# Two attention and mixture-of-experts layers over sixteen sequences of 256 tokens

A Trainium2 kernel in Tile, and a series of changes to it. Each change is traced through the code, then its result is given.

The kernel first records every operation in `Program`, where `add` derives predecessors from the regions that an operation reads, writes or shares. `order` then picks an issue order, `place` packs the SBUF buffers into shared `cell{k}` tiles, and `run` emits the instructions in that order. In layer 0 each sequence of 256 tokens is normalised, projected with high and low float32r parts, rotated, and transposed into `T1`, `KH` and `KL`. For each head, two score matmuls per query half feed a maximum on VectorE and an exponential on ScalarE whose row sums go to `den`, and the value products of four heads collect in `av`. The reciprocals of `den` are transposed, stored to a DRAM buffer of `rdd`, read back broadcast into `bcn` and multiplied with `av`.

## The inputs

The reference program's inputs, by name, type and shape:

~~~text
L0_attn_x: float32 [16, 256, 128]
L0_attn_Wq: float32 [1024, 128]
L0_attn_Wk: float32 [256, 128]
L0_attn_Wv: float32 [256, 128]
L0_attn_Wo: float32 [128, 1024]
L0_attn_qA: float32 [8, 128]
L0_attn_qB: float32 [1024, 8]
L0_attn_kA: float32 [8, 128]
L0_attn_kB: float32 [256, 8]
L0_attn_vA: float32 [8, 128]
L0_attn_vB: float32 [256, 8]
L0_attn_oA: float32 [8, 1024]
L0_attn_oB: float32 [128, 8]
L0_ffn_router_w: float32 [8, 128]
L0_ffn_router_b: float32 [8]
L0_ffn_lang_w: float32 [4, 128]
L0_ffn_lang_b: float32 [4]
L0_ffn_w1: float32 [8, 128, 512]
L0_ffn_b1: float32 [8, 512]
L0_ffn_w2: float32 [8, 512, 128]
L0_ffn_b2: float32 [8, 128]
L1_attn_W_qkv: float32 [128, 384]
L1_attn_b_qkv: float32 [384]
L1_attn_W_out: float32 [128, 128]
L1_attn_b_out: float32 [128]
L1_ffn_gw: float32 [128, 32]
L1_ffn_gb: float32 [32]
L1_ffn_w1: float32 [32, 128, 64]
L1_ffn_b1: float32 [32, 64]
L1_ffn_w3: float32 [32, 128, 64]
L1_ffn_b3: float32 [32, 64]
L1_ffn_w2: float32 [32, 64, 128]
L1_ffn_b2: float32 [32, 128]
L1_ffn_sw1: float32 [128, 128]
L1_ffn_sb1: float32 [128]
L1_ffn_sw3: float32 [128, 128]
L1_ffn_sb3: float32 [128]
L1_ffn_sw2: float32 [128, 128]
L1_ffn_sb2: float32 [128]
~~~

## The kernel

This version passes the check below. Parts that the changes do not touch are left out, as marked.

~~~python
import math
from contextlib import ExitStack
import concourse.bass as bass
import concourse.tile as tile
from concourse import mybir
from concourse.ap import dram_disjoint_views
from concourse._compat import with_exitstack
F32 = mybir.dt.float32
F32R = mybir.dt.float32r
BF16 = mybir.dt.bfloat16
I32 = mybir.dt.int32
U32 = mybir.dt.uint32
AF = mybir.ActivationFunctionType
ALU = mybir.AluOpType
AX = mybir.AxisListType
PSUM = bass.MemoryType.PSUM
SP = mybir.EngineType.SP
P = 128
NB = 16
NT = 32
T = NT * P
D = 128
EPS = 1e-5
HQ, HKV, HD = 16, 4, 64
E0, K0, F0, SL0 = 8, 2, 512, 256
W0 = 2 * F0 + 4 + D
H1, D1 = 16, 8
E1, K1, F1, SL1 = 32, 4, 64, 256
W1 = 4 * F1 + 1
GROUPS = ((0, 14), (14, 16))
WD = 2 * P + D + 2
def bc(ap, shape):
    return ap.to_broadcast(shape)
LAT = {"PE": 0.2, "ACT": 0.13, "DVE": 0.13, "POOL": 0.08, "SP": 2.3}
STICK = 8.0
TO = {"PE": 0.15, "POOL": 0.1, "SP": 0.6}
class View:
    def __init__(self, buf, chain, shape, dtype, region):
        self.buf, self.chain, self.shape = buf, chain, tuple(shape)
        self.dtype, self.region = dtype, region
    def _then(self, step, shape, dtype=None, region=None):
        return View(self.buf, self.chain + (step,), shape, dtype or self.dtype,
                    region or self.region)
    def __getitem__(self, idx):
        idx = idx if isinstance(idx, tuple) else (idx,)
        shape, axis, spans = [], 0, []
        for i in idx:
            if i is None:
                shape.append(1)
                continue
            n = self.shape[axis]
            if isinstance(i, int):
                spans.append((i, i + 1))
            else:
                lo, hi, st = i.indices(n)
                spans.append((lo, hi))
                shape.append((hi - lo + st - 1) // st)
            axis += 1
        shape += self.shape[axis:]
# ... lines 60 to 64 left out
    def rearrange(self, pat, **kw):
        left, right = (s.strip() for s in pat.split("->"))
        size, axis, tok = dict(kw), 0, left.replace("(", " ( ").replace(")", " ) ").split()
        k = 0
        while k < len(tok):
            n = self.shape[axis]
            if tok[k] == "(":
                e = tok.index(")", k)
                names = tok[k + 1:e]
                free = [m for m in names if m not in size]
                for m in names:
                    if m in size:
                        n //= size[m]
                for m in free:
                    size[m] = n
                k = e
            else:
                size[tok[k]] = n
            k += 1
            axis += 1
        shape, grp = [], None
        for m in right.replace("(", " ( ").replace(")", " ) ").split():
            if m == "(":
                grp = 1
            elif m == ")":
                shape.append(grp)
                grp = None
            elif grp is None:
                shape.append(size[m])
            else:
                grp *= size[m]
        return self._then(lambda a: a.rearrange(pat, **kw), shape)
    def bitcast(self, dt):
        return self._then(lambda a: a.bitcast(dt), self.shape, dt)
    def to_broadcast(self, shape):
        return self._then(lambda a: a.to_broadcast(shape), shape)
    def get(self):
        a = self.buf.get()
        for f in self.chain:
            a = f(a)
        return a
    def free(self):
        n = 1
        for s in self.shape[1:]:
            n *= s
        return n
class Buf:
    def __init__(self, tag, cap, psum, shape, dtype):
        self.tag, self.cap, self.psum, self.shape, self.dtype = tag, cap, psum, shape, dtype
        self.slot = None
        self.real, self.first, self.users = None, None, []
        self.acc = {"r": [], "w": [], "c": []}
        self.view = View(self, (), shape, dtype, tuple((0, n) for n in (tuple(shape) + (1,))[:2]))
    def get(self):
        if self.real is None:
            t, shape = self.slot, self.shape
            n = 1
            for s in shape[1:]:
                n *= s
            t = t[: shape[0], :n]
            if self.dtype not in (t.dtype, None):
                t = t.bitcast(self.dtype)
            if len(shape) == 3:
                t = t.rearrange("p (a b) -> p a b", a=shape[1])
            elif len(shape) == 4:
                t = t.rearrange("p (a b c) -> p a b c", a=shape[1], b=shape[2])
            self.real = t
        return self.real
class Op:
    __slots__ = ("eng", "dur", "fn", "preds", "succs", "left", "prio", "idx", "allocs",
                 "ready", "start", "end", "lat", "bufs", "tbl")
def _overlap(a, b):
    return all(x[0] < y[1] and y[0] < x[1] for x, y in zip(a, b))
class Program:
    def __init__(self):
        self.ops, self.t, self.bufs, self.gate = [], 0.0, [], None
    def at(self, t):
        self.t = t
    def buf(self, shape, dtype, tag=None, cap=1, psum=False):
        b = Buf(tag, cap, psum, shape, dtype)
        if not psum:
            self.bufs.append(b)
        return b.view
    def token(self, tag=None, cap=1):
        return Buf(tag, cap, False, (1, 1), None).view
    def add(self, eng, dur, fn, reads=(), writes=(), shared=(), lat=None):
        op = Op()
        op.eng, op.dur, op.fn = eng, dur, fn
        op.lat = LAT[eng] if lat is None else lat
        op.tbl = None
        op.prio, op.idx = self.t, len(self.ops)
        op.preds, op.succs, op.allocs, op.bufs = {}, [], [], []
        if self.gate is not None:
            op.preds[self.gate] = -1
        for kind, views in (("r", reads), ("w", writes), ("c", shared)):
            for v in views:
                b = v.buf
                hits = {"r": "wc", "w": "rwc", "c": "rw"}[kind]
                for h in hits:
                    for reg, o in b.acc[h]:
                        if o is not op and _overlap(reg, v.region):
                            raw = kind == "r" or h == "c"
                            op.preds[o] = max(op.preds.get(o, 0), 1 if raw else 0)
        for kind, views in (("r", reads), ("w", writes), ("c", shared)):
            for v in views:
                b = v.buf
                if kind == "w":
                    for h in "rwc":
                        b.acc[h] = [z for z in b.acc[h]
                                    if not (z[0][0][0] >= v.region[0][0]
                                            and z[0][0][1] <= v.region[0][1]
                                            and z[0][1][0] >= v.region[1][0]
                                            and z[0][1][1] <= v.region[1][1])]
                b.acc[kind].append((v.region, op))
                if not b.users or b.users[-1] is not op:
                    b.users.append(op)
                if b.tag is not None:
                    if b.first is None:
                        b.first = op
                        op.allocs.append(b)
                    elif b.first is not op:
                        op.preds.setdefault(b.first, -1)
        for o, raw in op.preds.items():
            o.succs.append((op, raw))
        op.left = len(op.preds)
        op.ready = 0.0
        self.ops.append(op)
        return op
    @staticmethod
    def wait(o, eng, raw):
        if raw < 0:
            return 0.0
        if o.eng == eng:
            if eng == "SP":
                return o.lat
            return o.lat if raw and eng != "PE" else 0.0
        return o.lat + TO.get(eng, 0.0)
    def order(self):
        avail, free, slots, queue = {}, {}, {}, {}
        for op in sorted(self.ops, key=lambda o: (o.prio, o.idx)):
            for b in op.allocs:
                if not b.psum:
                    queue.setdefault(b.tag, []).append(b)
        for q in queue.values():
            q.reverse()
        for op in self.ops:
            avail.setdefault(op.eng, [])
            free[op.eng] = 0.0
            if op.left == 0:
                avail[op.eng].append(op)
        freed = {}
        banks = {k: None for k in range(8)}
        def released(b, eng):
            if b is None:
                return 0.0
            if id(b) in freed:
                return freed[id(b)]
            t = 0.0
            for u in b.users:
                if u.start is None:
                    return None
                t = max(t, u.end + self.wait(u, eng, 0))
            freed[id(b)] = t
            return t
# ... lines 229 to 232 left out
        while len(done) < n:
            best = None
            for e, ops in avail.items():
                lo, cand = None, []
                for op in ops:
                    t = max(op.ready, free[e])
                    ok = True
                    for b in op.allocs:
                        if b.psum:
                            r = [(released(banks[k], e), k) for k in b.cap]
                            r = [z for z in r if z[0] is not None]
                            if not r:
                                ok = False
                                break
                            r, b.slot = min(r)
                            t = max(t, r)
                            continue
# ... lines 250 to 259 left out
                    if not ok:
                        continue
                    if op.tbl not in (None, table):
                        t += max(1.3, STICK - (t - since))
                    cand.append((t, op))
                    if lo is None or t < lo:
                        lo = t
# ... lines 267 to 274 left out
            if best is None:
                msg = [(o.eng, o.prio, o.idx, [b.tag for b in o.allocs])
                       for ops in avail.values() for o in ops]
                held = {k: (b.tag, b.first.idx, [u.idx for u in b.users if u.start is None])
                        for k, b in banks.items() if b}
                raise RuntimeError(f"no order: {sorted(msg, key=lambda m: m[1:3])[:8]} {held}")
            t, op = best
            if op.tbl not in (None, table):
                t += 1.3 - max(1.3, STICK - (t - since))
                t = max(t, free["ACT"] + 1.3)
                table, since = op.tbl, t
            op.start, op.end = t, t + op.dur
            free[op.eng] = op.end
            avail[op.eng].remove(op)
            for b in op.allocs:
                if b.psum:
                    banks[b.slot] = b
                else:
                    slots[b.tag].append(b)
                    queue[b.tag].pop()
            for s, raw in op.succs:
                s.ready = max(s.ready, op.end + self.wait(op, s.eng, raw))
                s.left -= 1
                if s.left == 0:
# ... lines 299 to 321 left out
    def run(self, sbp, banks):
        order = self.order()
        for op in order:
            for b in op.allocs:
                if b.psum:
                    b.slot = banks[b.slot]
        for k, (n, kind, bufs) in enumerate(self.place()):
            t = sbp.tile([P, n], kind, name=f"cell{k}", tag=f"cell{k}")
            for b in bufs:
                b.slot = t
        for op in order:
            op.fn()
def _views(x, acc):
    if isinstance(x, View):
        acc.append(x)
def _val(x):
    return x.get() if isinstance(x, View) else x
class Engine:
    def __init__(self, prog, name, real):
        self.prog, self.name, self.real = prog, name, real
# ... lines 342 to 401 left out
def mk_kernel(ctx, tc, a, out, stop=None):
    nc = tc.nc
    pg = Program()
    V, A, G, PE, S = (Engine(pg, n, e) for n, e in (
        ("DVE", nc.vector), ("ACT", nc.scalar), ("POOL", nc.gpsimd), ("PE", nc.tensor),
        ("SP", nc.sync)))
    sbp = ctx.enter_context(tc.tile_pool(name="sb", bufs=1))
    psp = ctx.enter_context(tc.tile_pool(name="ps", bufs=1, space=PSUM))
    TL0 = 0
    PBUFS = {"s": (0, 1, 2), "t": (3,), "m": (4, 5), "av": (6, 7),
             "s1": (0, 1, 2, 3), "e1": (0, 1, 2, 3), "m1": (4, 5), "av1": (6, 7)}
    banks = [psp.tile([P, 512], F32, name=f"bank{k}", tag=f"bank{k}") for k in range(8)]
    O0 = {"ln": -18, "kv": -17, "ktr": -14, "q0": -15, "q1": -9, "qtr0": -7.5, "qtr1": 0, "dq": 1,
          "s": -4, "mx": -0.5, "ex": 2.5, "t": 0, "cp": -1, "av": 2, "rd": 0, "nrm": -5, "out": 6, "rt": 2}
    O1 = {"ga": -18, "ln": -21, "qkv": -26, "st": -17, "m": -12, "q2": 4, "e": 6, "av": 14, "o": 33,
          "rt": 34}
    CPV = (0, 2, 4, 5, 6, 8, 10, 12, 14, 15)
    def sb(shape, name, bufs=3, dt=F32):
        return pg.buf(shape, dt, name, bufs)
    def keep(shape, name, dt=F32):
        return pg.buf(shape, dt)
    def bank(tag, shape):
        v = pg.buf([P, 512], F32, tag, PBUFS[tag], True)
        k = 1
        for s in shape:
            k *= s
        v = v[:, :k]
        if len(shape) == 2:
            v = v.rearrange("p (a b) -> p a b", a=shape[0])
        elif len(shape) == 3:
            v = v.rearrange("p (a b c) -> p a b c", a=shape[0], b=shape[1])
        return v
    def dma(dst, src, reads=(), writes=(), shared=()):
        outs, ins = [], []
        _views(dst, outs)
        _views(src, ins)
        n = (outs or ins)[0]
        byt = 4 * n.free() * n.shape[0]
        return pg.add("SP", 0.46, lambda: nc.sync.dma_start(_val(dst), _val(src)),
                      ins + list(reads), outs + list(writes), shared, 2.3 + byt / 3.6e5)
    def load(name, shape, src, dt=F32):
        t = keep(shape, name, dt)
        dma(t, src)
        return t
    ident = load("ident", [P, P], a["c_ident"])
    x_sb = keep([P, NT, D], "x_sb")
    xin = a["x"].rearrange("(t p) d -> p t d", p=P)
    dma(x_sb[:, 0:2, :], xin[:, 0:2, :])
    def lt(name, shape, src):
        t = sb(shape, name, 1)
        dma(t, src)
        return t
    wq = lt("wq", [P, 1024], a["wqT"])
# ... lines 455 to 460 left out
    vb = lt("vb", [8, 256], a["vBT"])
    cq = load("cq", [P, 2, HD], a["c_cq"])
    sq = load("sq", [P, 2, HD], a["c_sq"])
    ck = load("ck", [P, 2, HD], a["c_ck"])
    sk = load("sk", [P, 2, HD], a["c_sk"])
    ob = lt("ob", [8, P], a["oBT"])
    oa = lt("oa", [8, 1024], a["oA"])
    wo = load("wo", [P, 8, D], a["woT"])
    for c in range(1, 16):
        dma(x_sb[:, 2 * c : 2 * c + 2, :], xin[:, 2 * c : 2 * c + 2, :])
    upf = lt("upf", [P, P], a["c_upper"])
    iota = load("iota", [P, 40], a["c_iota"])
# ... lines 473 to 479 left out
    V.memset(zero, 0.0)
    def layer_norm(src, n, tag, bufs=2):
        st = sb([P, n, 6], "st" + tag)
        mv = sb([P, n, 2], "mv" + tag)
        rs = sb([P, n], "rs" + tag)
        h = sb([P, n, D], tag, bufs)
        for i in range(n):
            V.bn_stats(st[:, i, :], src[:, i, :])
        for i in range(n):
            V.bn_aggr(mv[:, i, :], st[:, i, :])
        G.tensor_scalar(rs, mv[:, :, 1], EPS, None, ALU.add)
        G.tensor_tensor(rs, rs, half[:, 0:n], ALU.pow)
        for i in range(n):
            V.tensor_scalar(h[:, i, :], src[:, i, :], mv[:, i, 0:1], rs[:, i : i + 1],
                            ALU.subtract, ALU.mult)
        return h
    def transposed(h, n, tag, also=()):
        pt = bank(tag, [n, P])
        for i in range(n):
            PE.transpose(pt[:, i, :], h[:, i, :], ident, also=also)
        return pt
    def split_T(h, tag, bk="m"):
        hi = sb([P, 2, P], tag + "h", 2, F32R)
        lo = sb([P, 2, P], tag + "l", 2, F32R)
        pt = transposed(h, 2, bk, [hi, lo])
        A.copy(hi, pt)
        V.tensor_tensor(lo, pt, hi.bitcast(F32), ALU.subtract)
        return hi, lo
    def split_w(w, shape, name):
        hi, lo = keep(shape, name + "h", F32R), keep(shape, name + "l", F32R)
        A.copy(hi, w)
        V.tensor_tensor(lo, w, hi.bitcast(F32), ALU.subtract)
        return hi, lo
    def route_common(gr, ix, tabs, t0, n, h, bk):
# ... lines 514 to 537 left out
        def scatter(m, i, k):
            off, src = pos_all[:, t0 + i, k : k + 1], h[:, i, :]
            pg.add("POOL", 1.04, lambda: nc.gpsimd.indirect_dma_start(
                out=gr.xv[m], out_offset=bass.IndirectOffsetOnAxis(ap=off.get(), axis=0),
                in_=src.get(), in_offset=None), [src, off], [], [gr.xt], 2.5)
        for i in range(n):
            for k in range(Kk):
                scatter((t0 + i - gr.t0) * Kk + k, i, k)
    class Group:
        def __init__(self, n, lay, b0, b1, Ek, Kk, SLk):
            self.b0, self.b1, self.t0, self.t1 = b0, b1, 2 * b0, 2 * b1
            tok = 256 * (b1 - b0)
            self.E, self.K, self.SL, self.R = Ek, Kk, SLk, tok + SLk
            self.S = tok * Kk // SLk + Ek - 1
            self.sfx = f"{lay}"
            rows = (Ek + 1) * self.R
            self.xb = nc.dram_tensor(f"xb{lay}{n}", [rows, D], F32, kind="Internal").ap()
            self.yb = nc.dram_tensor(f"yb{lay}{n}", [self.S * SLk, D], F32, kind="Internal").ap()
            self.nx = (self.t1 - self.t0) * Kk
            self.xv = dram_disjoint_views(self.xb, self.nx + 1)
            self.xt, self.yt = pg.token(), pg.token()
            self.base, self.carry = keep([P, Ek], "base"), keep([P, Ek], "carry")
            for t in (self.base, self.carry):
                V.tensor_scalar(t, iota[:, 0:Ek], float(self.R), float(SLk), ALU.mult, ALU.add)
            pad = self.xv[self.nx].rearrange("(e r) d -> e r d", e=Ek + 1)[:, 0:SLk, :]
            dma(pad.rearrange("e (p i) d -> p e (i d)", p=P),
                bc(zero[:, None, : SLk // P * D], [P, Ek + 1, SLk // P * D]), shared=[self.xt])
    G0 = [Group(n, 0, b0, b1, E0, K0, SL0) for n, (b0, b1) in enumerate(GROUPS)]
    pos0 = keep([P, NT, K0], "pos0", I32)
    posf0 = keep([P, NT, K0], "posf0")
    ixf0 = keep([P, NT, K0], "ixf0")
    tabs0 = (pos0, posf0, ixf0)
    wgt0 = keep([P, NT, K0], "wgt0")
    rw = load("rw", [P, 12], a["rw"])
    rb = load("rb", [P, 12], a["rb"])
    rdd = [nc.dram_tensor(f"rdd{i}", [4, 256], F32, kind="Internal").ap() for i in range(8)]
    rdt = [pg.token() for i in range(8)]
    for c in range(2):
        lp = bank("m", [512])
        PE.matmul(lp, qa, qb[:, c * 512 : (c + 1) * 512], start=True, stop=True)
        sl = wq[:, c * 512 : (c + 1) * 512]
        V.scalar_tensor_tensor(sl, lp, 2.0, sl, ALU.mult, ALU.add)
    lp = bank("m", [512])
    PE.matmul(lp[:, 0:256], ka, kb, start=True, stop=True)
    PE.matmul(lp[:, 256:512], va_, vb, start=True, stop=True)
    V.scalar_tensor_tensor(wkv, lp, 2.0, wkv, ALU.mult, ALU.add)
    wkvh, wkvl = split_w(wkv, [P, 512], "wkv")
    wqh, wql = split_w(wq, [P, 1024], "wq")
    for c in range(2):
        lp = bank("m", [4, P])
        for j in range(4):
            jj = 4 * c + j
            PE.matmul(lp[:, j, :], oa[:, jj * P : (jj + 1) * P], ob, start=True, stop=True)
        wc = wo[:, 4 * c : 4 * c + 4, :]
        V.scalar_tensor_tensor(wc, lp, 2.0, wc, ALU.mult, ALU.add)
    def rope(src, nh, ct, st, i, key):
        t1 = sb([P, nh, HD], "t1" + key, 2)
        t2 = sb([P, nh, HD], "t2" + key, 2)
        V.tensor_tensor(t1, src, bc(ct[:, i, None, :], [P, nh, HD]), ALU.mult)
        V.tensor_tensor(t2[:, :, 0:32], src[:, :, 32:64],
                        bc(st[:, i, None, 0:32], [P, nh, 32]), ALU.mult)
        V.tensor_tensor(t2[:, :, 32:64], src[:, :, 0:32],
                        bc(st[:, i, None, 32:64], [P, nh, 32]), ALU.mult)
        return t1, t2
    def proj(hi, lo, i, wh, wl, c0, n):
        pq = bank("m", [n])
        cs = slice(c0, c0 + n)
        PE.matmul(pq, hi[:, i, :], wh[:, cs], start=True, stop=False)
        PE.matmul(pq, lo[:, i, :], wh[:, cs], start=False, stop=False)
        PE.matmul(pq, hi[:, i, :], wl[:, cs], start=False, stop=True)
        return pq
    def l0_qkv(b):
        def step(name, k=0.0):
            pg.at(TL0 + HQ * b + O0[name] + k)
        xb = x_sb[:, 2 * b : 2 * b + 2, :]
        step("ln")
        h = layer_norm(xb, 2, "h")
        hi, lo = split_T(h, "hT")
        vt = sb([P, 2, 256], "VT", 2)
        KH = sb([P, HKV, 256], "KH", 2, F32R)
        KL = sb([P, HKV, 256], "KL", 2, F32R)
        T1 = [sb([P, 8, 256], "T1", 4, F32R) for _ in range(2)]
        ks = {}
        for i in range(2):
            step("kv", i)
            pk = proj(hi, lo, i, wkvh, wkvl, 0, 512)
            A.copy(vt[:, i, :], pk[:, 256:512])
            t1, t2 = rope(pk[:, 0:256].rearrange("p (h d) -> p h d", h=HKV), HKV, ck, sk, i, "k")
            G.tensor_tensor(t1, t1, t2, ALU.add)
            kb_ = bc(t1[:, :, None, :], [P, HKV, 2, HD])
            kh = sb([P, HKV, 2, HD], "kh", 2)
            kl = sb([P, HKV, 2, HD], "kl", 2)
            A.copy(kh.bitcast(F32R), kb_)
            G.tensor_tensor(kl, kb_, kh, ALU.subtract)
            ks[0, i], ks[1, i] = kh, kl
        for w, dst in ((0, KH), (1, KL)):
            for c in range(2):
                step("ktr", 2 * w + c)
                pt = bank("m", [2, 2, P])
                for hh in range(2):
                    for i in range(2):
                        PE.transpose(pt[:, hh, i, :], ks[w, i][:, 2 * c + hh, :, :]
                                     .rearrange("p a b -> p (a b)"), ident)
                A.copy(dst[:, 2 * c : 2 * c + 2, :], pt.rearrange("p a b c -> p a (b c)"))
        for c in range(2):
            qs = []
            for i in range(2):
                step(f"q{c}", i)
                pq = proj(hi, lo, i, wqh, wql, c * 512, 512)
                t1, t2 = rope(pq.rearrange("p (h d) -> p h d", h=8), 8, cq, sq, i, "q")
                q = sb([P, 8, 2, HD], f"qs{i}", 2)
                G.tensor_tensor(q[:, :, 0, :].bitcast(F32R), t1, t2, ALU.add)
                G.tensor_tensor(t1, t1, q[:, :, 0, :], ALU.subtract)
                G.tensor_tensor(q[:, :, 1, :], t1, t2, ALU.add)
                qs.append(q)
            for d in range(4):
                step(f"qtr{c}", d * O0["dq"])
                pt = bank("m", [2, 2, P])
                for hh in range(2):
                    for i in range(2):
                        PE.transpose(pt[:, hh, i, :], qs[i][:, 2 * d + hh, :, :]
                                     .rearrange("p a b -> p (a b)"), ident)
                A.copy(T1[c][:, 2 * d : 2 * d + 2, :], pt.rearrange("p a b c -> p a (b c)"))
        return T1, KH, KL, vt
    def l0_heads(b, T1, KH, KL, vt):
        ao = sb([P, 8, 256], "ao", 2)
        for g in range(HKV):
            av = bank("av", [2, 256])
            den = sb([P, 2, 4], "den")
            for j in range(2):
                pts = []
                for e in range(2):
                    h = 4 * g + 2 * j + e
                    pg.at(TL0 + HQ * b + h + O0["s"])
                    sp = bank("s", [2, 256])
                    for i in range(2):
                        lh = T1[h // 8][:, h % 8, i * P : (i + 1) * P]
                        PE.matmul(sp[:, i, :], lh, KH[:, g, :], start=True, stop=False)
                        PE.matmul(sp[:, i, :], lh, KL[:, g, :], start=False, stop=True)
                    nm = sb([P, 2], "nm", 4)
                    pg.at(TL0 + HQ * b + h + O0["mx"])
                    V.tensor_reduce(nm, sp, AX.X, ALU.max, negate=True)
                    pr = sb([P, 2, 256], "pr", 3)
                    pg.at(TL0 + HQ * b + h + O0["ex"])
                    for i in range(2):
                        A.activation(pr[:, i, :], sp[:, i, :], AF.Exp, bias=nm[:, i : i + 1],
                                     accum_out=den[:, i, h % 4 : h % 4 + 1])
                    tp = bank("t", [2, 256])
                    pg.at(TL0 + HQ * b + h + O0["t"])
                    for kt in range(2):
                        for i in range(2):
                            PE.transpose(tp[:, kt, i * P : (i + 1) * P],
                                         pr[:, i, kt * P : (kt + 1) * P], ident)
                    pt = sb([P, 2, 256], "pt", 4)
                    pg.at(TL0 + HQ * b + h + O0["cp"])
                    if h % 16 in CPV:
                        V.tensor_copy(pt, tp)
                    else:
                        A.copy(pt, tp)
                    pts.append(pt)
                pg.at(TL0 + HQ * b + h + O0["av"])
                for kt in range(2):
                    for e in range(2):
                        PE.matmul(av[64 * e : 64 * e + 64, j, :], vt[:, kt, g * HD : (g + 1) * HD],
                                  pts[e][:, kt, :], start=(kt == 0), stop=(kt == 1))
            rd = sb([P, 2, 4], "rd")
            pg.at(TL0 + HQ * b + 4 * g + 3 + O0["rd"])
            V.reciprocal(rd, den)
            rt = bank("m", [256])
            for i in range(2):
                PE.transpose(rt[0:4, i * P : (i + 1) * P], rd[:, i, :], ident)
            r4 = sb([4, 256], "r4")
            A.copy(r4, rt[0:4, :])
            n = (b * HKV + g) % 8
            dv = rdd[n]
            dma(dv, r4, writes=[rdt[n]])
            bcn = sb([P, 2, 256], "bcn", 3)
            for s in range(2):
                dma(bcn[64 * s : 64 * s + 64, :, :],
                    bass.AP(dv.tensor, dv.offset + s * 256, [[0, 64], [512, 2], [1, 256]]),
                    reads=[rdt[n]])
            pg.at(TL0 + HQ * b + 4 * g + 3 + O0["nrm"])
            V.tensor_tensor(ao[:, 2 * g : 2 * g + 2, :], av, bcn, ALU.mult)
        xb = x_sb[:, 2 * b : 2 * b + 2, :]
        pg.at(TL0 + HQ * b + 15 + O0["out"])
        po = bank("m", [2, D])
        for i in range(2):
            for j in range(7, -1, -1):
                PE.matmul(po[:, i, :], ao[:, j, i * P : (i + 1) * P], wo[:, j, :],
                          start=(j == 7), stop=(j == 0))
        V.tensor_tensor(xb, po, xb, ALU.add)
    def route0(gr, t0, n):
        h = layer_norm(x_sb[:, t0 : t0 + n, :], n, "h2", 2)
        pt = transposed(h, n, "m")
        hT = sb([P, n, P], "h2T", 2)
        A.copy(hT, pt)
        lg = bank("m", [n, 12])
        for i in range(n):
            PE.matmul(lg[:, i, :], hT[:, i, :], rw, start=True, stop=True)
        L = sb([P, n, 12], "L")
# ... lines 738 to 775 left out
    ORDER = [("L0", 0), ("M0", 0), ("L1", 0), ("M0", 1), ("L1", 1), ("M1", 0), ("D1", 1)]
    def l0():
        q = l0_qkv(0)
        n = 0
        for b in range(NB):
# ... lines 781 to 783 left out
            if b == G0[n].b1:
                n += 1
            pg.at(TL0 + HQ * b + 15 + O0["rt"])
            if b % 2 == 1:
                route0(G0[n], 2 * b - 2, 4)
# ... lines 789 to 793 left out
    if stop == "a0":
        dma(out.rearrange("(t p) d -> p t d", p=P), x_sb)
        with nc.allow_low_precision("x"), tc.manual_schedule():
            pg.run(sbp, banks)
        return
    def slot_table(gr):
        Ek, Rk, SLk, Sk, sfx = gr.E, gr.R, gr.SL, gr.S, gr.sfx
        carry, basev = gr.carry, gr.base
        sh = int(math.log2(SLk))
        ng = (Sk + P - 1) // P
        cnt = sb([P, Ek], "cnt" + sfx, 1)
        V.tensor_tensor(cnt, carry, basev, ALU.subtract)
        V.tensor_scalar(cnt, cnt, float(SLk - 1), None, ALU.add)
        ci = sb([P, Ek], "ci" + sfx, 1, I32)
        V.tensor_copy(ci, cnt)
        V.tensor_scalar(ci, ci, sh, None, ALU.arith_shift_right)
        nt = sb([P, Ek], "nt" + sfx, 1)
        V.tensor_copy(nt, ci)
# ... lines 812 to 814 left out
        V.tensor_tensor_scan(cum, one, nt, 0.0, ALU.mult, ALU.add)
        st = sb([P, Ek], "sta" + sfx, 1)
        V.tensor_tensor(st, cum, nt, ALU.subtract)
        dl = sb([P, Ek], "dl" + sfx, 1)
        V.scalar_tensor_tensor(dl, cum, float(SLk), carry, ALU.mult, ALU.subtract)
        tab = sb([P, ng, 2], "tab" + sfx, 1)
        cmp = sb([P, ng, Ek], "cmp" + sfx, 1)
# ... lines 822 to 826 left out
        for g in range(ng):
            V.tensor_scalar(cmp[:, g, :], cum, sv[:, g : g + 1], None, ALU.is_gt)
            V.scalar_tensor_tensor(oh[:, g, :], st, sv[:, g : g + 1], cmp[:, g, :],
                                   ALU.is_le, ALU.mult)
        V.tensor_reduce(ev, cmp, AX.X, ALU.add)
# ... lines 832 to 838 left out
        V.tensor_scalar(ev, ev, float(Ek * Rk), None, ALU.add)
        V.tensor_tensor(tab[:, :, 0], ev, bv, ALU.subtract)
        tp = bank("m", [ng, 128])
        for g in range(ng):
            PE.transpose(tp[0:2, g, :], tab[:, g, :], ident)
        ti = sb([2, ng * P], "ti" + sfx, 1, I32)
        V.tensor_copy(ti, tp[0:2].rearrange("p a b -> p (a b)"))
        t1 = sb([1, ng * P], "tr" + sfx, 1, I32)
        dma(t1, ti[1:2, :])
        return (ti, t1), dl
    def y_positions(gr, tabs, dl):
        Ek, Kk, t0, t1, sfx = gr.E, gr.K, gr.t0, gr.t1, gr.sfx
        pos_all, posf_all, ixf_all = tabs
        for c in range(t0, t1, 256 // Ek // Kk):
            ce = min(t1, c + 256 // Ek // Kk)
            CH = (ce - c) * Kk
            sl = lambda t: t[:, c:ce, :].rearrange("p t k -> p (t k)")
# ... lines 856 to 862 left out
    def slot_regs(rows, s, n, lim):
        tok, box = pg.token("regs", 2), {}
        def read():
            box["v"] = [nc.values_load_multi_w_load_instructions(
                t.get()[0:1, s : s + n], engines=[SP], min_val=0, max_val=lim[r],
                skip_runtime_bounds_check_because="slot tables are bounded by construction")[1]
                for r, t in enumerate(rows)]
        pg.add("SP", 0.1 * n, read, list(rows), [tok], lat=0.1)
        return tok, box
    def gather(dst, src, off, ytok):
        pg.add("POOL", 1.04, lambda: nc.gpsimd.indirect_dma_start(
            out=dst.get(), out_offset=None, in_=src,
            in_offset=bass.IndirectOffsetOnAxis(ap=off.get(), axis=0)), [off, ytok], [dst],
            lat=2.5)
    GRP = 8
# ... lines 878 to 914 left out
    def moe0(gr):
        pg.at(gr.tm)
        rows, dl = slot_table(gr)
        for s in range(gr.S):
            if s % GRP == 0:
                pg.at(gr.tm + 1.5 * s)
                tok, box = slot_regs(rows, s, min(GRP, gr.S - s), (E0 * gr.R, E0 - 1))
            slot0(gr, s, tok, box)
        pg.at(gr.tm + 3)
        y_positions(gr, tabs0, dl)
# ... lines 925 to 948 left out
    NBUF = 3
    QS, KS, VS = [], [], []
    for n in range(NBUF):
# ... lines 952 to 957 left out
        G.memset(VS[n][:, :, :, 8:9], math.sqrt(D))
    def stackT(src, dst):
        dst = dst if isinstance(dst, list) else [dst, dst]
        for c in range(2):
            pt = bank("m1", [2, 2, P])
            for gg in range(2):
                g = 2 * c + gg
                for i in range(2):
                    PE.transpose(pt[:, gg, i, :], src[:, i, 4 * g : 4 * g + 4, :]
                                 .rearrange("p a b -> p (a b)"), ident, also=[dst[c]])
            yield c, pt
    def stack_q(src, tag):
        dst = sb([P, 4, 256], tag, 2, F32R)
        for c, pt in stackT(src, dst):
            A.copy(dst[:, 2 * c : 2 * c + 2, :], pt.rearrange("p a b c -> p a (b c)"))
        return dst
    KD, NKD = [], 2
    for n in range(NKD):
        KD.append([keep([P, 2, 4, 256], "KD", F32R) for _ in range(2)])
        for t in KD[n]:
            for g in range(2):
                G.memset(t[:, g].bitcast(F32), 0.0)
    def stack_k(src, dst):
        for c, pt in stackT(src, dst):
            for j in range(4):
                rs = slice(32 * j, 32 * j + 32)
                A.copy(dst[c][rs, :, j, :], pt[rs].rearrange("p a b c -> p a (b c)"))
# ... lines 985 to 1080 left out
    def route1(gr, t0, n):
# ... lines 1082 to 1088 left out
        L = sb([P, n, E1], "L1")
# ... lines 1090 to 1140 left out
    NH = 4
    HH = []
# ... lines 1143 to 1168 left out
    def shared(tm, c):
        pg.at(tm)
        gt = shared_hidden(c)
        xb = x_sb[:, 4 * c : 4 * c + 4, :]
        po = bank("m", [4, D])
        for i in range(4):
            PE.matmul(po[:, i, :], gt[:, i, :], sw2, start=True, stop=True)
        V.tensor_tensor(xb, po, xb, ALU.add)
    cwd = nc.dram_tensor("cwd", [E1, (NT - TD0) * P], F32, kind="Internal").ap()
    cwt = pg.token()
    def dense1(tm, step):
        n4 = (NT - TD0) // 4
        pg.at(tm)
# ... lines 1182 to 1280 left out
    def l1(B1, g0, g1):
        pg.at(B1 + O1["ga"])
        q = l1_pre(B1, g0, g0.b0)
        for b in range(g0.b0, g0.b1):
            if b + 1 < g0.b1:
                pg.at(B1 + 16 * (b + 1 - g0.b0) + O1["ga"])
                qn = l1_pre(B1, g0, b + 1)
            l1_heads(B1 - 16 * g0.b0, b, *q)
            pg.at(B1 + 16 * (b - g0.b0) + O1["rt"])
            if b % 2 == 1:
                route1(g1, 2 * b - 2, 4)
            q = qn
# ... lines 1293 to 1374 left out
def kernel(**inputs):
# ... lines 1376 to 1381 left out
    for n, v in d.items():
        arrays[f"in_{n}_dram"] = v
        aps[n] = nc.dram_tensor(f"in_{n}_dram", v.shape, mybir.dt.from_np(v.dtype),
                                kind="ExternalInput").ap()
    out = nc.dram_tensor("out_0_dram", (T, D), F32, kind="ExternalOutput").ap()
# ... lines 1387 to 1391 left out
~~~

## The check

Each version is built for the chip and then run in the instruction-level simulator with its race detector on. The run must end, and the outputs must be finite and agree with the reference within bounds. A version can fail by a data race (a PSUM bank conflict among them), a semaphore race, a deadlock, NaN or inf, wrong values, a read of memory that it has not written, or a refusal by the build. The simulator fills memory that was never written with NaN and refuses most reads of bytes that still belong to an earlier tile. Tile gives a tile its slot at its first write; tiles of one tag take their slots in the order in which the code first writes them, while other ready work may be reordered; a deadlock over slots is found when the kernel is built.

## Change 1, to the kernel above

~~~diff
--- before.py
+++ after.py
@@ -570,7 +570,7 @@
     wgt0 = keep([P, NT, K0], "wgt0")
     rw = load("rw", [P, 12], a["rw"])
     rb = load("rb", [P, 12], a["rb"])
-    rdd = [nc.dram_tensor(f"rdd{i}", [4, 256], F32, kind="Internal").ap() for i in range(8)]
+    rdd = [nc.dram_tensor(f"rdd{i}", [8, P], F32, kind="Internal").ap() for i in range(8)]
     rdt = [pg.token() for i in range(8)]
     for c in range(2):
         lp = bank("m", [512])
@@ -617,53 +617,62 @@
         KH = sb([P, HKV, 256], "KH", 2, F32R)
         KL = sb([P, HKV, 256], "KL", 2, F32R)
         T1 = [sb([P, 8, 256], "T1", 4, F32R) for _ in range(2)]
-        ks = {}
+        ks = []
         for i in range(2):
             step("kv", i)
             pk = proj(hi, lo, i, wkvh, wkvl, 0, 512)
             A.copy(vt[:, i, :], pk[:, 256:512])
             t1, t2 = rope(pk[:, 0:256].rearrange("p (h d) -> p h d", h=HKV), HKV, ck, sk, i, "k")
-            G.tensor_tensor(t1, t1, t2, ALU.add)
-            kb_ = bc(t1[:, :, None, :], [P, HKV, 2, HD])
-            kh = sb([P, HKV, 2, HD], "kh", 2)
-            kl = sb([P, HKV, 2, HD], "kl", 2)
-            A.copy(kh.bitcast(F32R), kb_)
-            G.tensor_tensor(kl, kb_, kh, ALU.subtract)
-            ks[0, i], ks[1, i] = kh, kl
-        for w, dst in ((0, KH), (1, KL)):
-            for c in range(2):
-                step("ktr", 2 * w + c)
-                pt = bank("m", [2, 2, P])
-                for hh in range(2):
-                    for i in range(2):
-                        PE.transpose(pt[:, hh, i, :], ks[w, i][:, 2 * c + hh, :, :]
-                                     .rearrange("p a b -> p (a b)"), ident)
-                A.copy(dst[:, 2 * c : 2 * c + 2, :], pt.rearrange("p a b c -> p a (b c)"))
+            k = sb([P, HKV, HD], "ks", 4)
+            G.tensor_tensor(k, t1, t2, ALU.add)
+            ks.append(k)
+        step("ktr")
+        kp = bank("m", [2, 2, P])
+        for c in range(2):
+            for i in range(2):
+                PE.transpose(kp[:, c, i, :], ks[i][:, 2 * c : 2 * c + 2, :]
+                             .rearrange("p a b -> p (a b)"), ident, also=[KH])
+        kp = kp.rearrange("p a b c -> p a (b c)")
+        kf = sb([P, 2, 256], "kf", 2)
+        V.tensor_copy(kf, kp)
+        for s in range(2):
+            src = slice(64 * s, 64 * s + 64)
+            for r in (s, 1 - s):
+                dst = slice(64 * r, 64 * r + 64)
+                A.copy(KH[dst, s::2, :], kp[src])
+                G.tensor_tensor(KL[dst, s::2, :], kf[src], KH[src, s::2, :].bitcast(F32),
+                                ALU.subtract)
         for c in range(2):
             qs = []
             for i in range(2):
                 step(f"q{c}", i)
                 pq = proj(hi, lo, i, wqh, wql, c * 512, 512)
                 t1, t2 = rope(pq.rearrange("p (h d) -> p h d", h=8), 8, cq, sq, i, "q")
-                q = sb([P, 8, 2, HD], f"qs{i}", 2)
-                G.tensor_tensor(q[:, :, 0, :].bitcast(F32R), t1, t2, ALU.add)
-                G.tensor_tensor(t1, t1, q[:, :, 0, :], ALU.subtract)
-                G.tensor_tensor(q[:, :, 1, :], t1, t2, ALU.add)
+                q = sb([P, 8, HD], "qs", 4)
+                G.tensor_tensor(q, t1, t2, ALU.add)
                 qs.append(q)
-            for d in range(4):
+            for d in range(2):
                 step(f"qtr{c}", d * O0["dq"])
                 pt = bank("m", [2, 2, P])
                 for hh in range(2):
                     for i in range(2):
-                        PE.transpose(pt[:, hh, i, :], qs[i][:, 2 * d + hh, :, :]
-                                     .rearrange("p a b -> p (a b)"), ident)
-                A.copy(T1[c][:, 2 * d : 2 * d + 2, :], pt.rearrange("p a b c -> p a (b c)"))
+                        PE.transpose(pt[:, hh, i, :], qs[i][:, 4 * d + 2 * hh : 4 * d + 2 * hh + 2, :]
+                                     .rearrange("p a b -> p (a b)"), ident, also=[T1[c]])
+                pt = pt.rearrange("p a b c -> p a (b c)")
+                qf = sb([P, 2, 256], "qf", 2)
+                V.tensor_copy(qf, pt)
+                for s in range(2):
+                    src, dst = slice(64 * s, 64 * s + 64), slice(64 - 64 * s, 128 - 64 * s)
+                    hs = slice(4 * d + s, 4 * d + 4, 2)
+                    A.copy(T1[c][src, hs, :], pt[src])
+                    G.tensor_tensor(T1[c][dst, hs, :], qf[src], T1[c][src, hs, :].bitcast(F32),
+                                    ALU.subtract)
         return T1, KH, KL, vt
     def l0_heads(b, T1, KH, KL, vt):
         ao = sb([P, 8, 256], "ao", 2)
         for g in range(HKV):
             av = bank("av", [2, 256])
-            den = sb([P, 2, 4], "den")
+            den = sb([P, 4, 2], "den")
             for j in range(2):
                 pts = []
                 for e in range(2):
@@ -681,7 +690,7 @@
                     pg.at(TL0 + HQ * b + h + O0["ex"])
                     for i in range(2):
                         A.activation(pr[:, i, :], sp[:, i, :], AF.Exp, bias=nm[:, i : i + 1],
-                                     accum_out=den[:, i, h % 4 : h % 4 + 1])
+                                     accum_out=den[:, h % 4, i : i + 1])
                     tp = bank("t", [2, 256])
                     pg.at(TL0 + HQ * b + h + O0["t"])
                     for kt in range(2):
@@ -700,17 +709,16 @@
                     for e in range(2):
                         PE.matmul(av[64 * e : 64 * e + 64, j, :], vt[:, kt, g * HD : (g + 1) * HD],
                                   pts[e][:, kt, :], start=(kt == 0), stop=(kt == 1))
-            rd = sb([P, 2, 4], "rd")
+            rd = sb([P, 4, 2], "rd")
             pg.at(TL0 + HQ * b + 4 * g + 3 + O0["rd"])
             V.reciprocal(rd, den)
-            rt = bank("m", [256])
-            for i in range(2):
-                PE.transpose(rt[0:4, i * P : (i + 1) * P], rd[:, i, :], ident)
-            r4 = sb([4, 256], "r4")
-            A.copy(r4, rt[0:4, :])
+            rt = bank("m", [P])
+            PE.transpose(rt[0:8, :], rd.rearrange("p a b -> p (a b)"), ident)
+            r8 = sb([8, P], "r8")
+            A.copy(r8, rt[0:8, :])
             n = (b * HKV + g) % 8
             dv = rdd[n]
-            dma(dv, r4, writes=[rdt[n]])
+            dma(dv, r8, writes=[rdt[n]])
             bcn = sb([P, 2, 256], "bcn", 3)
             for s in range(2):
                 dma(bcn[64 * s : 64 * s + 64, :, :],
~~~

The change transposes K and Q before splitting them into high and low parts across partition halves, and moves the softmax reciprocals to a head-major [8, P] layout. Two things are to be checked: whether each head's halves of `T1` meet the matching halves of `KH` and `KL` in the score matmuls, and whether `den`, `rd`, `r8` and `rdd` keep the element order that the `bcn` loads read.

`k` is `[P, HKV, HD]`, so one transpose of heads 2c and 2c+1 leaves head 2c on partitions 0–63 of `kp` and head 2c+1 on 64–127. `kp[src]` therefore holds heads s and s+2, the ones `s::2` selects. `for r in (s, 1 - s)` writes `KH[src, s::2, :]` on its first trip, and the subtraction of both trips reads exactly that half, a read after write in `Program.add`. On the trip with r = 1 - s the outputs start 64 partitions away from their inputs, which is allowed because each operand carries its own start address. Both halves of `KH` end with the high part and both halves of `KL` with the low part. In `T1` a head of parity s has its high part on half s and its low part on the other. Summing 128 partitions gives (high + low) times `KH`, then times `KL`, for either placement.

`den[:, h % 4, i : i + 1]` is element 2h+i, with h the head within the group, and `rd` has the same shape. The transpose puts it on row 2h+i of `r8`, which `rdd` stores from float 256h+128i. The loads start at 256s+512j and run 256 floats: head 2j+s, the head at half s and index j of `av`.

Verdict: it passes the check.

Result: the version passed the check.

## Change 2, on top of change 1

~~~diff
--- before.py
+++ after.py
@@ -709,16 +709,17 @@
                     for e in range(2):
                         PE.matmul(av[64 * e : 64 * e + 64, j, :], vt[:, kt, g * HD : (g + 1) * HD],
                                   pts[e][:, kt, :], start=(kt == 0), stop=(kt == 1))
-            rd = sb([P, 4, 2], "rd")
+            rd = sb([P, 2, 4], "rd")
             pg.at(TL0 + HQ * b + 4 * g + 3 + O0["rd"])
             V.reciprocal(rd, den)
-            rt = bank("m", [P])
-            PE.transpose(rt[0:8, :], rd.rearrange("p a b -> p (a b)"), ident)
-            r8 = sb([8, P], "r8")
-            A.copy(r8, rt[0:8, :])
+            rt = bank("m", [256])
+            for i in range(2):
+                PE.transpose(rt[0:4, i * P : (i + 1) * P], rd[:, i, :], ident)
+            r4 = sb([4, 256], "r4")
+            A.copy(r4, rt[0:4, :])
             n = (b * HKV + g) % 8
             dv = rdd[n]
-            dma(dv, r8, writes=[rdt[n]])
+            dma(dv, r4, writes=[rdt[n]])
             bcn = sb([P, 2, 256], "bcn", 3)
             for s in range(2):
                 dma(bcn[64 * s : 64 * s + 64, :, :],
~~~

The change returns the reciprocal tile `rd` to [P, 2, 4], transposes it in two pieces and stores it through `r4` of shape [4, 256]. Two things are to be checked: whether `V.reciprocal(rd, den)` pairs each element of `rd` with the same query half and head in `den`, and whether `dma(dv, r4, ...)` has a source and destination of matching shape.

In the version it starts from, `accum_out=den[:, h % 4, i : i + 1]` fills a `[P, 4, 2]` tile, so head h of the group and query half i sit at element 2h+i. `rd` is now `[P, 2, 4]`, and `rd[:, i, :]` takes head h of half i from element 4i+h. `V.reciprocal(rd, den)` walks eight elements per partition on each side, so the counts agree and element n goes to element n. The two numberings meet only where h = 3i, which is head 0 in half 0 and head 3 in half 1. `rd[:, 0, 1]`, meant for head 1, holds head 0 of the other half, and `rd[:, 1, 0]` holds head 2 of half 0.

`r4` is `[4, 256]` and `dv` is `[8, P]`, 1,024 floats each. The Trainium skill's "DMA: Bandwidth & Descriptors" derives the engine count from each side's own slowest dimension, so the dimensions may differ. Each row of `r4` fills two rows of `dv`, at the floats `bcn` reads.

The store thus delivers six misplaced blocks of eight. `ao` is finite, but scaled by other rows' sums, and reaches the output through `wo`.

Verdict: it gives wrong values.

Result: the version gave wrong values.

~~~text
output 0 (16, 256, 128): relative error 5.553e-02 (under 2e-2 is asked for); farthest at (9, 197, 38): -1.8973653316497803 for -0.32034236192703247
~~~

## Change 3, to the kernel above

~~~diff
--- before.py
+++ after.py
@@ -700,17 +700,16 @@
                     for e in range(2):
                         PE.matmul(av[64 * e : 64 * e + 64, j, :], vt[:, kt, g * HD : (g + 1) * HD],
                                   pts[e][:, kt, :], start=(kt == 0), stop=(kt == 1))
-            rd = sb([P, 2, 4], "rd")
+            rd = sb([P, 4, 2], "rd")
             pg.at(TL0 + HQ * b + 4 * g + 3 + O0["rd"])
             V.reciprocal(rd, den)
-            rt = bank("m", [256])
-            for i in range(2):
-                PE.transpose(rt[0:4, i * P : (i + 1) * P], rd[:, i, :], ident)
-            r4 = sb([4, 256], "r4")
-            A.copy(r4, rt[0:4, :])
+            rt = bank("m", [P])
+            PE.transpose(rt[0:8, :], rd.rearrange("p a b -> p (a b)"), ident)
+            r8 = sb([8, P], "r8")
+            A.copy(r8, rt[0:8, :])
             n = (b * HKV + g) % 8
             dv = rdd[n]
-            dma(dv, r4, writes=[rdt[n]])
+            dma(dv, r8, writes=[rdt[n]])
             bcn = sb([P, 2, 256], "bcn", 3)
             for s in range(2):
                 dma(bcn[64 * s : 64 * s + 64, :, :],
~~~

The change makes `rd` a [P, 4, 2] tile, transposes it in one instruction and stores the result through `r8` of shape [8, P]. Two things are to be checked: whether `V.reciprocal(rd, den)` has operands that agree in shape and in head and query-half order, and whether `dma(dv, r8, ...)` matches the declared shape of `rdd`.

`den` stays `[P, 2, 4]`, and `accum_out=den[:, i, h % 4 : h % 4 + 1]` puts query half i of head h in the group at element 4i+h. `rd` is now `[P, 4, 2]`, whose element 2h+i stands for the same pair. `V.reciprocal(rd, den)` has eight elements per partition on each side and takes them in order, so element n of `rd` receives 1/`den` for half n//4 and head n%4. The pairings agree only at n = 0 and n = 7. Element 2, meant for head 1 in half 0, receives head 2 in half 0; element 1, meant for head 0 in half 1, receives head 1 in half 0.

The single transpose turns element n into row n of `r8`. `r8` is `[8, P]` and `dv` is `[4, 256]`, 1,024 floats on each side, so row n goes to floats 128n to 128n+127.

The `bcn` loads take head 2j+s from 256s+512j, hence rows 2h and 2h+1 for its two halves. Six of every eight blocks of `av` are multiplied by the reciprocal of another head's or half's sum. Every such sum is positive, so `ao` is finite and wrong.

Verdict: it gives wrong values.

Result: the version gave wrong values.

~~~text
output 0 (16, 256, 128): relative error 5.591e-02 (under 2e-2 is asked for); farthest at (13, 225, 110): 1.0817010402679443 for -0.754088282585144
~~~
